# A change to a kernel

A Trainium2 kernel in raw Bass for eight cores. Each change is traced through the code before it is run; then its result is given, and at the end why.

## The inputs

From the reference program:

~~~python
kernel_name = 'mk_adj_preln_d2_adj_r2_20bb8a'
~~~

The reference program's inputs, by name, type and shape, before any split over the cores:

~~~text
x: float32 [8, 1024, 128]
adj: float32 [1024, 1024]
L0_gnn_Ws: float32 [3, 128, 128]
L0_gnn_bias: float32 [128]
L1_gnn_weight_1: float32 [128, 128, 7]
~~~

## The kernel

This version passes the check below.

~~~python
from contextlib import ExitStack
import concourse.bass as bass
from concourse import mybir
F32 = mybir.dt.float32
F16 = mybir.dt.float16
BF16 = mybir.dt.bfloat16
I32 = mybir.dt.int32
U8 = mybir.dt.uint8
ALU = mybir.AluOpType
ACT = mybir.ActivationFunctionType
AX = mybir.AxisListType
CORES = 8
P = 128
EXPONENT = 0x7F800000
ONE_ULP = 1 << 23
BIAS = 127
LEAST_DEGREE = 2.0 ** -45
PART_LOG = 14
PART = 2.0 ** PART_LOG
H_SCALE = 2.0 ** 11
ROW_ROOT = 32.5
EPS = 1e-5
SCALE_BYTE = 102.4
ROOT_BYTE = 94.9
HEAD = 5
BATCHES = ((0,), (1,), (2,), (3,), (4,), (5,), (6,), (7, 8))
def build(nc, x, adj_t, w0, bias, w1, out):
    _, M, F = x.shape
    N = M * P
    HALF = N // 2
    Q = M // 2
    with ExitStack() as ctx:
        def sb(name, shape, dt=F32):
            return ctx.enter_context(nc.sbuf_tensor(name, shape, dt))
        def sem(name):
            return ctx.enter_context(nc.semaphore(name))
        A32 = sb("A32", [P, M, M, P])
        ATh = sb("ATh", [P, M, M, P], F16)
        ATl = sb("ATl", [P, M, M, P], F16)
        AZh = sb("AZh", [P, M, P], F16)
        AZl = sb("AZl", [P, M, P], F16)
        A32z = sb("A32z", [P, P])
        x_in = sb("x_in", [P, M, F])
        xb = sb("xb", [P, M, F])
        xn = sb("xn", [P, M, F])
        x2 = sb("x2", [P, M, F])
        R0 = sb("R0", [P, M, F])
        G = sb("G", [P, M, F])
        HW = sb("HW", [P, M, 2, F])
        HV = sb("HV", [P, M, 4, F])
        XV = sb("XV", [P, M, F])
        R = sb("R", [P, M, F])
        result = sb("result", [P, M, F])
        Zh = [sb(f"Zh{i}", [P, M, F], F16) for i in range(2)]
        Zl = [sb(f"Zl{i}", [P, M, F], F16) for i in range(2)]
        hT = sb("hT", [P, N])
        hTh = sb("hTh", [P, N], F16)
        hTl = sb("hTl", [P, N], F16)
        wcat = [sb("w0_in", [P, 3, F]), sb("w1_in", [P, 7, F])]
        NB = [3, 4]
        Wh = sb("Wh", [P, NB[1] * F], F16)
        Wl = sb("Wl", [P, NB[1] * F], F16)
        bias_b = sb("bias_b", [P, F])
        ident = sb("ident", [P, P])
        ident_bf = sb("ident_bf", [P, P], BF16)
        ones_bf = sb("ones_bf", [P, P], BF16)
        ones_16 = sb("ones_16", [P, 1], F16)
        ones_rows_bf = sb("ones_rows_bf", [5, P], BF16)
        idle_src = sb("idle_src", [P, 4 * P], BF16)
        seed = sb("seed", [P, 1])
        first_root = sb("first_root", [P, 1])
        bn6 = sb("bn6", [P, M, 6])
        moments = sb("moments", [P, M, 2])
        var, sd, r0, nt, nt2, rstd, shift = (sb(n, [P, M]) for n in "var sd r0 nt nt2 rstd shift".split())
        gmax = sb("gmax", [P, M + 1])
        gmax_bf = gmax[:, :].bitcast(BF16).rearrange("p (m h) -> p m h", h=2)
        scale, back = (sb(n, [P, M + 1]) for n in "scale back".split())
        root_in, root, positive, rinv0, rinv, d0, d1, dinv, drho, dr2 = (
            sb(n, [P, M]) for n in "root_in root positive rinv0 rinv d0 d1 dinv drho dr2".split())
        zw0, zrow1, alpha0, alpha1, ev2, ev3, ev4 = (
            sb(n, [P, M]) for n in "zw0 zrow1 alpha0 alpha1 ev2 ev3 ev4".split())
        squares = sb("squares", [P, 5])
        squares_bf = squares[:, :].bitcast(BF16).rearrange("p (m h) -> p m h", h=2)
        frinv = sb("frinv", [P, 1])
        bcols, bcolp = sb("bcols", [P, 5]), sb("bcolp", [P, 5])
        bmax, bdiag, bound = sb("bmax", [5, 1]), sb("bdiag", [5, 5], BF16), sb("bound", [P, 5])
        wscale1, wback1, k0, c1k, dk = (
            sb(n, [P, 1]) for n in "wscale1 wback1 k0 c1k dk".split())
        c0, c0inv, c1, c1inv, c2, c2inv, c3, c3inv, c4, c4inv, grow, growp, growi, q2, q2p, q2i = (
            sb(n, [P, 1]) for n in
            "c0 c0inv c1 c1inv c2 c2inv c3 c3inv c4 c4inv grow growp growi q2 q2p q2i".split())
        def bank(name):
            return ctx.enter_context(nc.psum_tensor(name, [P, 512], F32))
        psY = [bank("psY0"), bank("psY1")]
        psT = [bank("psT0"), bank("psT1")]
        psW = [bank(f"psW{i}") for i in range(4)]
        Y_BANKS = (psY[0], psY[1], psW[0], psW[1], psW[2], psW[3], psT[0], psT[1])
        HW_BANKS = Y_BANKS[Q:]
        HV_BANKS = Y_BANKS[0:3]
        deg_ps = psY[0][:, 0:M]
        total_ps = psY[1][:, 0:M + 1]
        f_ps = psY[1][:, M + 1:M + 2]
        b_ps = psT[1][:, 0:P]
        x_landed = [sem(f"x_landed{a}") for a in range(2)]
        adj_landed = [sem(f"adj_landed{k}") for k in range(M)]
        (w0_landed, w1_landed, bias_landed, out_landed, consts, ident_made, dve_step, w0_ready, w1_ready,
         gram, gram_max, total, scaled, zeroed, at_hi, at_lo, at_lo_head, at_lo_last, zd_hi, zd_lo, diag_hi, diag_lo,
         ln_var, ln_sd, ln_shift, xn_first, xn_act, xn_pool, xn_dve, xT_done, hT_hi, hT_lo,
         w_hi, w_lo, w1_scaled, g_done, hw_done, hw_copied, g_copied, degrees, root_in_ready, root_ready, f_col, f_sum, z_scale,
         b_squares, b_roots, b_cols, b_row_ps, b_row, b_bc_ps, b_bound_read,
         z_hi, z_lo, y_done, r_made, r0_done, xb_done, x2_done, hv_ps, hv_copied, xv_made,
         result_made) = (sem(n) for n in """w0_landed w1_landed bias_landed out_landed consts ident_made dve_step w0_ready
         w1_ready gram gram_max total scaled zeroed at_hi at_lo at_lo_head at_lo_last zd_hi zd_lo diag_hi diag_lo
         ln_var ln_sd ln_shift xn_first xn_act xn_pool xn_dve xT_done hT_hi hT_lo
         w_hi w_lo w1_scaled g_done hw_done hw_copied g_copied degrees root_in_ready root_ready f_col f_sum z_scale
         b_squares b_roots b_cols b_row_ps b_row b_bc_ps b_bound_read
         z_hi z_lo y_done r_made r0_done xb_done x2_done hv_ps hv_copied xv_made result_made""".split())
        def half(a):
            return slice(a * HALF, (a + 1) * HALF)
        def node_tile(t):
            return slice(t * P, (t + 1) * P)
        def tiles(a):
            return range(a * Q, (a + 1) * Q)
        def in_bank(t):
            return slice((t % Q) * F, (t % Q + 1) * F)
        def g_tile(t):
            return psW[t // Q][:, in_bank(t)]
        def y_tile(p, t):
            if p == 2:
                return Y_BANKS[Q + t // 2][:, t % 2 * F:(t % 2 + 1) * F]
            return Y_BANKS[t][:, 0:F]
        def slot(r):
            return r
        def batch_of(r):
            return [i for i, b in enumerate(BATCHES) if slot(r) in b][0]
        def y_count(p, t):
            return p * M + t + 1
        def z_ready(p, k):
            return p * M + k + 1
        def r_count(p, t):
            return {0: 0, 2: M, 3: 2 * M}[p] + t + 1
        def upper_half(ap):
            return ap.bitcast(BF16).rearrange("p (i h) -> p i h", h=2)[:, :, 1]
        block = ctx.enter_context(nc.Block())
        @block.sync
        def _(sp):
            def load_block(r):
                sp.dma_start(A32[:, r, :, :].rearrange("p k i -> p (k i)"), adj_t[r]).then_inc(adj_landed[r], 16)
            sp.dma_start(x_in[:, 0:Q, :], x[:, 0:Q, :]).then_inc(x_landed[0], 16)
            sp.dma_start(x_in[:, Q:M, :], x[:, Q:M, :]).then_inc(x_landed[1], 16)
            load_block(0)
            sp.dma_start(wcat[0][:, :, :], w0).then_inc(w0_landed, 16)
            for r in range(1, M):
                load_block(r)
            sp.dma_start(wcat[1][:, :, :], w1).then_inc(w1_landed, 16)
            sp.dma_start(bias_b[:, :], bias.partition_broadcast(P)).then_inc(bias_landed, 16)
            for t in range(M):
                sp.wait_ge(result_made, t + 1)
                sp.dma_start(out[t], result[:, t, :]).then_inc(out_landed, 16)
            sp.wait_ge(out_landed, 16 * M)
        @block.gpsimd
        def _(pool):
            nc.gpsimd.memset(ident[:, :], 0.0).then_inc(ident_made, 1)
            pool.wait_ge(ident_made, 1)
            nc.gpsimd.affine_select(out=ident[:, :], in_=ident[:, :], compare_op=ALU.not_equal, fill=1.0, base=0,
                                    pattern=[[-1, P]], channel_multiplier=1).then_inc(ident_made, 1)
            def zero_diagonal(out_ap, in_ap, done):
                nc.gpsimd.affine_select(out=out_ap, in_=in_ap, compare_op=ALU.not_equal, fill=0.0, base=0,
                                        pattern=[[-1, P]], channel_multiplier=1).then_inc(done, 1)
            def zero_hi(r):
                pool.wait_ge(at_hi, r + 1)
                zero_diagonal(AZh[:, r, :], ATh[:, r, r, :], zd_hi)
            def zero_lo(r):
                pool.wait_ge(at_lo_head, r + 1)
                zero_diagonal(AZl[:, r, :], ATl[:, r, r, :], zd_lo)
            pool.wait_ge(w0_landed, 16)
            nc.gpsimd.tensor_tensor(wcat[0][:, 1, :], wcat[0][:, 1, :], wcat[0][:, 0, :], ALU.subtract).then_inc(w0_ready, 1)
            pool.wait_ge(w0_ready, 1)
            nc.gpsimd.tensor_scalar(wcat[0][:, 0, :], wcat[0][:, 0, :], 2.0, 1.0, ALU.mult, ALU.mult).then_inc(w0_ready, 1)
            for r in range(M - 1):
                zero_hi(r)
                if r == M - 3:
                    pool.wait_ge(adj_landed[M - 1], 16)
                    zero_diagonal(A32z[:, :], A32[:, M - 1, M - 1, :], zeroed)
                zero_lo(r)
            pool.wait_ge(z_lo, M)
            pool.wait_ge(w1_landed, 16)
            for k in range(3):
                nc.gpsimd.tensor_tensor(wcat[1][:, k, :], wcat[1][:, k, :], wcat[1][:, k + 4, :], ALU.add).then_inc(w1_ready, 1)
            pool.wait_ge(bias_landed, 16)
            for a in range(2):
                pool.wait_ge(x_landed[a], 16)
            for t in range(M):
                nc.gpsimd.tensor_tensor(xb[:, t, :], x_in[:, t, :], bias_b[:, :], ALU.add).then_inc(xb_done, 1)
                pool.wait_ge(xb_done, t + 1)
                pool.wait_ge(hw_copied, t // 2 + 1)
                nc.gpsimd.tensor_tensor(R0[:, t, :], xb[:, t, :], HW[:, t, 0, :], ALU.add).then_inc(r0_done, 1)
            for a in range(2):
                pool.wait_ge(ln_shift, 2 + a)
                t = tiles(a)[3]
                nc.gpsimd.tensor_scalar(xn[:, t, :], x2[:, t, :], rstd[:, t:t + 1], shift[:, t:t + 1],
                                        ALU.mult, ALU.add).then_inc(xn_pool, 1)
            for t in range(M):
                pool.wait_ge(x2_done, t + 1)
                pool.wait_ge(hv_copied, t + 1)
                nc.gpsimd.tensor_tensor(XV[:, t, :], x2[:, t, :], HV[:, t, 3, :], ALU.add).then_inc(xv_made, 1)
        @block.scalar
        def _(act):
            def deviation(call, s):
                act.wait_ge(ln_var, call + 1)
                nc.scalar.activation(sd[:, s], var[:, s], ACT.Sqrt).then_inc(ln_sd, 1)
            def normalise(call, src, ts):
                act.wait_ge(ln_shift, call + 1)
                for t in ts:
                    nc.scalar.activation(xn[:, t, :], src[:, t, :], ACT.Identity, scale=rstd[:, t:t + 1],
                                         bias=shift[:, t:t + 1]).then_inc(xn_act, 1)
            def adjacency_hi(r):
                act.wait_ge(adj_landed[r], 16)
                act.wait_ge(scaled, batch_of(r) + 1)
                if r == M - 1:
                    nc.scalar.activation(ATh[:, r, 0:r, :], A32[:, r, 0:r, :], ACT.Copy, scale=scale[:, slot(r):slot(r) + 1])
                    act.wait_ge(zeroed, 1)
                    nc.scalar.activation(AZh[:, r, :], A32z[:, :], ACT.Copy,
                                         scale=scale[:, slot(r):slot(r) + 1]).then_inc(at_hi, 1)
                else:
                    nc.scalar.activation(ATh[:, r, :, :], A32[:, r, :, :], ACT.Copy,
                                         scale=scale[:, slot(r):slot(r) + 1]).then_inc(at_hi, 1)
            def last_diagonal_hi():
                r = M - 1
                nc.scalar.activation(ATh[:, r, r, :], A32[:, r, r, :], ACT.Copy,
                                     scale=scale[:, slot(r):slot(r) + 1]).then_inc(diag_hi, 1)
            def transposed(call, ps):
                act.wait_ge(xT_done, call + 1)
                nc.scalar.activation(hT[:, half(call)], ps[:, :], ACT.Relu, scale=1 / H_SCALE).then_inc(hT_hi, 1)
            def transposed_hi(call, ps):
                act.wait_ge(xT_done, call + 1)
                nc.scalar.activation(hTh[:, half(call % 2)], ps[:, :], ACT.Relu).then_inc(hT_hi, 1)
            def weights_hi():
                act.wait_ge(w1_scaled, 1)
                act.wait_ge(w1_ready, 3)
                nc.scalar.activation(Wh[:, :], wcat[1][:, 0:NB[1], :].rearrange("p k o -> p (k o)"), ACT.Copy,
                                     scale=wscale1[:, :]).then_inc(w_hi, 1)
            def split_hi(p, k, src, s):
                nc.scalar.activation(Zh[p % 2][:, k, :], src, ACT.Copy, scale=s).then_inc(z_hi, 1)
            def g_to_sbuf(a):
                act.wait_ge(g_done, (a + 1) * Q)
                nc.scalar.activation(G[:, a * Q:(a + 1) * Q, :].rearrange("p t f -> p (t f)"), psW[a][:, :],
                                     ACT.Copy).then_inc(g_copied, 1)
            def hw_to_sbuf(i):
                act.wait_ge(hw_done, i + 1)
                ps = HW_BANKS[i][:, :].rearrange("p (t w f) -> p t w f", t=2, w=2)
                nc.scalar.activation(HW[:, 2 * i:2 * i + 2, :, :], ps, ACT.Copy).then_inc(hw_copied, 1)
            def hv_to_sbuf(t):
                act.wait_ge(hv_ps, t + 1)
                nc.scalar.activation(HV[:, t, :, :].rearrange("p v f -> p (v f)"), HV_BANKS[t % 3][:, :], ACT.Copy,
                                     scale=wback1[:, :]).then_inc(hv_copied, 1)
            act.wait_ge(consts, 7)
            nc.scalar.activation(first_root[:, :], seed[:, :], ACT.Sqrt)
            act.wait_ge(ident_made, 2)
            nc.scalar.activation(ident_bf[:, :], ident[:, :], ACT.Copy).then_inc(ident_made, 1)
            deviation(0, slice(0, M))
            adjacency_hi(0)
            normalise(0, x_in, range(3, 6))
            adjacency_hi(1)
            transposed(0, psW[2])
            adjacency_hi(2)
            normalise(0, x_in, range(6, 7))
            adjacency_hi(3)
            normalise(0, x_in, range(7, M))
            adjacency_hi(4)
            transposed(1, psW[3])
            adjacency_hi(5)
            adjacency_hi(6)
            adjacency_hi(7)
            g_to_sbuf(0)
            g_to_sbuf(1)
            last_diagonal_hi()
            act.wait_ge(root_in_ready, 1)
            nc.scalar.activation(root[:, :], root_in[:, :], ACT.Sqrt).then_inc(root_ready, 1)
            act.wait_ge(z_scale, 1)
            for k in range(M):
                act.wait_ge(g_copied, k // Q + 1)
                split_hi(0, k, G[:, k, :], zw0[:, k:k + 1])
            for i in range(Q):
                hw_to_sbuf(i)
            act.wait_ge(b_squares, 1)
            nc.scalar.activation(bcols[:, :], squares[:, :], ACT.Sqrt).then_inc(b_roots, 1)
            act.wait_ge(z_scale, 2)
            for t in range(M):
                act.wait_ge(r_made, r_count(0, t))
                split_hi(1, t, R[:, t, :], zrow1[:, t:t + 1])
                if t == Q - 1:
                    weights_hi()
            deviation(1, slice(0, Q))
            normalise(1, x2, tiles(0)[:1])
            transposed_hi(2, psW[0])
            act.wait_ge(z_scale, 3)
            hv_to_sbuf(0)
            deviation(2, slice(Q, M))
            act.wait_ge(hv_copied, 1)
            split_hi(2, 0, HV[:, 0, 0, :], c2[:, :])
            hv_to_sbuf(1)
            normalise(2, x2, tiles(1)[:1])
            act.wait_ge(hv_copied, 2)
            split_hi(2, 1, HV[:, 1, 0, :], c2[:, :])
            for t in range(2, M):
                hv_to_sbuf(t)
                act.wait_ge(hv_copied, t + 1)
                split_hi(2, t, HV[:, t, 0, :], c2[:, :])
                if t == 2:
                    transposed_hi(3, psW[1])
            for p, s in ((3, c3), (4, c4)):
                for t in range(M):
                    act.wait_ge(r_made, r_count(p - 1, t))
                    split_hi(p, t, R[:, t, :], s[:, :])
        @block.tensor
        def _(pe):
            def norm_transposes(call, ps):
                for t in tiles(call % 2):
                    last = nc.tensor.transpose(ps[:, in_bank(t)], xn[:, t, :], ident[:, :])
                last.then_inc(xT_done, 1)
            def gram_of(blocks, ps):
                for i, b in enumerate(blocks):
                    last = nc.tensor.matmul(ps, upper_half(b), upper_half(b), start=(i == 0), stop=(i == len(blocks) - 1))
                return last
            def gram_bank(s):
                b = [i for i, batch in enumerate(BATCHES) if s in batch][0]
                i = BATCHES[b].index(s)
                return psT[b % 2][:, i * P:(i + 1) * P]
            def adjacency_gram(r):
                pe.wait_ge(adj_landed[r], 16)
                gram_of([A32[:, r, k, :] for k in range(M)], gram_bank(slot(r))).then_inc(gram, 1)
            def batch_total(b):
                pe.wait_ge(gram_max, b + 1)
                if b > 0:
                    pe.wait_ge(scaled, b)
                s = slice(BATCHES[b][0], BATCHES[b][-1] + 1)
                nc.tensor.matmul(total_ps[:, s], ones_bf[:, :], gmax_bf[:, s, 1], start=True, stop=True).then_inc(total, 1)
            def state_weights(out_ps, t, blocks):
                pe.wait_ge(hT_hi, t // Q + 1)
                return nc.tensor.matmul(out_ps, hT[:, node_tile(t)], wcat[0][:, blocks, :].rearrange("p k o -> p (k o)"),
                                        start=True, stop=True)
            def split_degrees(r):
                others = [k for k in range(M) if k != r]
                pe.wait_ge(at_hi, r + 1)
                for k in others:
                    nc.tensor.matmul(deg_ps[:, r:r + 1], ATh[:, r, k, :], ones_16[:, :], start=(k == others[0]), stop=False)
                if r < M - 1:
                    pe.wait_ge(zd_hi, r + 1)
                nc.tensor.matmul(deg_ps[:, r:r + 1], AZh[:, r, :], ones_16[:, :], start=False, stop=False)
                if r < M - 1:
                    pe.wait_ge(zd_lo, r + 1)
                else:
                    pe.wait_ge(at_lo_last, 1)
                nc.tensor.matmul(deg_ps[:, r:r + 1], AZl[:, r, :], ones_16[:, :], start=False, stop=False)
                pe.wait_ge(at_lo, r + 1)
                for k in others:
                    last = nc.tensor.matmul(deg_ps[:, r:r + 1], ATl[:, r, k, :], ones_16[:, :], start=False,
                                            stop=(k == others[-1]))
                last.then_inc(degrees, 1)
            def keep_clock_up(ps, n):
                for _ in range(n):
                    nc.tensor.matmul(ps[:, :], ident_bf[:, :], idle_src[:, :], start=True, stop=True)
            def first_products(t):
                state_weights(g_tile(t), t, slice(0, 1)).then_inc(g_done, 1)
            def second_product(t):
                return state_weights(HW_BANKS[t // 2][:, t % 2 * 2 * F:(t % 2 + 1) * 2 * F], t, slice(1, 3))
            def second_products(i):
                second_product(2 * i)
                second_product(2 * i + 1).then_inc(hw_done, 1)
            def adjacency(p, t, k):
                if p < 2 and k == t:
                    return AZh[:, t, :], AZl[:, t, :]
                return ATh[:, t, k, :], ATl[:, t, k, :]
            def bank_free(p, t):
                if p == 0:
                    if t in (2, 3):
                        pe.wait_ge(g_copied, 2)
                    elif t >= Q:
                        pe.wait_ge(hw_copied, t - Q + 1)
                    if t == M - 1:
                        pe.wait_ge(b_bound_read, 1)
                elif p == 1:
                    pe.wait_ge(r_made, r_count(0, t))
                elif p == 2:
                    if t % 2 == 0:
                        pe.wait_ge(x2_done, t // 2 + Q + 1)
                elif p == 3:
                    if t < Q:
                        pe.wait_ge(hv_copied, M)
                        pe.wait_ge(hT_lo, 2)
                    else:
                        pe.wait_ge(r_made, r_count(2, (t - Q) * 2 + 1))
                else:
                    pe.wait_ge(r_made, r_count(3, t))
            def product(p, t, ks):
                z, zl = Zh[p % 2], Zl[p % 2]
                if ks[0] == 0:
                    bank_free(p, t)
                if p == 0 and ks[0] == 0:
                    pe.wait_ge(at_hi, t + 1)
                    pe.wait_ge(at_lo, t + 1)
                    pe.wait_ge(zd_hi, min(t + 1, M - 1))
                    pe.wait_ge(zd_lo, min(t + 1, M - 1))
                for k in ks:
                    first = k == 0 and (p != 2 or t % 2 == 0)
                    h, l = adjacency(p, t, k)
                    pe.wait_ge(z_hi, z_ready(p, k))
                    nc.tensor.matmul(y_tile(p, t), h, z[:, k, :], start=first, stop=False)
                    nc.tensor.matmul(y_tile(p, t), l, z[:, k, :], start=False, stop=False)
                    pe.wait_ge(z_lo, z_ready(p, k))
                    last = nc.tensor.matmul(y_tile(p, t), h, zl[:, k, :], start=False,
                                            stop=(k == M - 1 and (p != 2 or t % 2 == 1)))
                    if k == M - 1:
                        last.then_inc(y_done, 1)
            def hv_high_products(t):
                if t >= 3:
                    pe.wait_ge(hv_copied, t - 2)
                pe.wait_ge(w_lo, 1)
                pe.wait_ge(hT_hi, t // Q + 3)
                h, ps = hTh[:, node_tile(t)], HV_BANKS[t % 3][:, :]
                nc.tensor.matmul(ps, h, Wh[:, :], start=True, stop=False)
                nc.tensor.matmul(ps, h, Wl[:, :], start=False, stop=False)
            def hv_low_products(t):
                pe.wait_ge(hT_lo, t // Q + 1)
                nc.tensor.matmul(HV_BANKS[t % 3][:, :], hTl[:, node_tile(t)], Wh[:, :], start=False,
                                 stop=True).then_inc(hv_ps, 1)
            def hv_products(t):
                hv_high_products(t)
                hv_low_products(t)
            def column_of_product(k):
                for t in range(M):
                    if k == 0:
                        bank_free(2, t)
                    h, l = adjacency(2, t, k)
                    pe.wait_ge(z_hi, z_ready(2, k))
                    nc.tensor.matmul(y_tile(2, t), h, Zh[0][:, k, :], start=(k == 0 and t % 2 == 0), stop=False)
                    nc.tensor.matmul(y_tile(2, t), l, Zh[0][:, k, :], start=False, stop=False)
                for t in range(M):
                    h, l = adjacency(2, t, k)
                    pe.wait_ge(z_lo, z_ready(2, k))
                    nc.tensor.matmul(y_tile(2, t), h, Zl[0][:, k, :], start=False, stop=False)
            pe.wait_ge(ident_made, 3)
            pe.wait_ge(consts, 7)
            keep_clock_up(psW[0], 16)
            adjacency_gram(0)
            keep_clock_up(psW[0], 2)
            batch_total(0)
            keep_clock_up(psW[0], 4)
            adjacency_gram(1)
            keep_clock_up(psW[0], 3)
            batch_total(1)
            pe.wait_ge(xn_first, 1)
            pe.wait_ge(xn_act, 1)
            norm_transposes(0, psW[2])
            keep_clock_up(psW[0], 1)
            adjacency_gram(2)
            keep_clock_up(psW[0], 2)
            batch_total(2)
            keep_clock_up(psW[0], 2)
            pe.wait_ge(w0_ready, 2)
            first_products(0)
            adjacency_gram(3)
            split_degrees(0)
            batch_total(3)
            first_products(1)
            adjacency_gram(4)
            split_degrees(1)
            batch_total(4)
            first_products(2)
            first_products(3)
            adjacency_gram(5)
            pe.wait_ge(xn_act, 5)
            norm_transposes(1, psW[3])
            batch_total(5)
            split_degrees(2)
            adjacency_gram(6)
            gram_of([wcat[0][:, i, :] for i in range(NB[0])], gram_bank(M)).then_inc(gram, 1)
            split_degrees(3)
            batch_total(6)
            second_product(0)
            adjacency_gram(7)
            split_degrees(4)
            first_products(4)
            batch_total(7)
            first_products(5)
            first_products(6)
            first_products(7)
            split_degrees(5)
            second_product(1).then_inc(hw_done, 1)
            second_product(2)
            split_degrees(6)
            second_product(3).then_inc(hw_done, 1)
            split_degrees(7)
            second_product(4)
            second_product(5).then_inc(hw_done, 1)
            pe.wait_ge(f_col, 1)
            nc.tensor.matmul(f_ps, ones_bf[:, :], squares_bf[:, 1:2, 1], start=True, stop=True).then_inc(f_sum, 1)
            second_product(6)
            for t in (0, 1):
                product(0, t, [0])
            second_product(7).then_inc(hw_done, 1)
            for k in range(1, M):
                for t in (0, 1):
                    product(0, t, [k])
            product(0, 2, range(M))
            pe.wait_ge(hw_copied, Q)
            pe.wait_ge(w1_ready, 3)
            gram_of([wcat[1][:, i, :] for i in range(NB[1])], b_ps).then_inc(gram, 1)
            product(0, 3, range(M))
            pe.wait_ge(b_cols, 1)
            nc.tensor.matmul(b_ps[0:5, :], upper_half(bcolp[:, :]), ident_bf[:, :], start=True,
                             stop=True).then_inc(b_row_ps, 1)
            product(0, 4, range(M))
            pe.wait_ge(b_row, 1)
            nc.tensor.matmul(b_ps[:, 0:5], ones_rows_bf[:, :], bdiag[:, :], start=True, stop=True).then_inc(b_bc_ps, 1)
            product(0, 5, range(M))
            product(0, 6, range(M))
            product(0, 7, range(M))
            def product_behind(p, head, last):
                for k in range(M):
                    for t in range(head):
                        product(p, t, [k])
                for t in range(head, last):
                    product(p, t, range(M))
            product_behind(1, 3, M - 1)
            pe.wait_ge(xn_act, M - 2)
            pe.wait_ge(xn_dve, 1)
            pe.wait_ge(xn_pool, 1)
            norm_transposes(2, psW[0])
            product(1, M - 1, range(M))
            pe.wait_ge(diag_lo, 1)
            hv_high_products(0)
            hv_high_products(1)
            hv_low_products(0)
            hv_low_products(1)
            hv_products(2)
            hv_products(3)
            column_of_product(0)
            pe.wait_ge(xn_act, M - 1)
            pe.wait_ge(xn_dve, 2)
            pe.wait_ge(xn_pool, 2)
            norm_transposes(3, psW[1])
            column_of_product(1)
            column_of_product(2)
            hv_products(4)
            hv_products(5)
            hv_products(6)
            column_of_product(3)
            hv_products(7)
            column_of_product(4)
            for t in range(M):
                product(2, t, range(Q + 1, M))
            product_behind(3, 4, M)
            product_behind(4, 4, M)
        @block.vector
        def _(dve):
            steps = [0]
            def step(instruction):
                instruction.then_inc(dve_step, 1)
                steps[0] += 1
                return steps[0]
            def tile_statistics(t, src, made=0):
                if made:
                    dve.wait_ge(x2_done, made)
                return step(nc.vector.bn_stats(bn6[:, t, :], src[:, t, :]))
            def norm_variance(ts, statistics):
                for t, n in zip(ts, statistics):
                    dve.wait_ge(dve_step, n)
                    last = nc.vector.bn_aggr(moments[:, t, :], bn6[:, t, :])
                dve.wait_ge(dve_step, step(last))
                s = slice(ts[0], ts[-1] + 1)
                nc.vector.tensor_scalar(var[:, s], moments[:, s, 1], EPS, None, ALU.add).then_inc(ln_var, 1)
            def norm_factors(call, s):
                dve.wait_ge(ln_sd, call + 1)
                n = step(nc.vector.reciprocal(r0[:, s], sd[:, s]))
                dve.wait_ge(dve_step, n)
                n = step(nc.vector.tensor_tensor(nt[:, s], r0[:, s], var[:, s], ALU.mult))
                dve.wait_ge(dve_step, n)
                n = step(nc.vector.scalar_tensor_tensor(nt2[:, s], nt[:, s], -0.5 * H_SCALE, r0[:, s], ALU.mult, ALU.mult))
                dve.wait_ge(dve_step, n)
                n = step(nc.vector.scalar_tensor_tensor(rstd[:, s], nt2[:, s], 1.5 * H_SCALE, r0[:, s], ALU.add, ALU.mult))
                dve.wait_ge(dve_step, n)
                nc.vector.scalar_tensor_tensor(shift[:, s], moments[:, s, 0], -1.0, rstd[:, s], ALU.mult,
                                               ALU.mult).then_inc(ln_shift, 1)
            def normalise(src, ts, done=xn_dve):
                for t in ts:
                    last = nc.vector.tensor_scalar(xn[:, t, :], src[:, t, :], moments[:, t, 0:1], rstd[:, t:t + 1],
                                                   ALU.subtract, ALU.mult)
                last.then_inc(done, 1)
            def transposed_lo(call, ps):
                h = half(call % 2)
                dve.wait_ge(hT_hi, call + 1)
                nc.vector.scalar_tensor_tensor(hTl[:, h], ps[:, :], 0.0, hTh[:, h], ALU.max, ALU.subtract).then_inc(hT_lo, 1)
            def power_of_two(out_ap, in_ap):
                return step(nc.vector.tensor_scalar(out_ap.bitcast(I32), in_ap.bitcast(I32), EXPONENT, None, ALU.bitwise_and))
            def inverse_power(out_ap, pow_ap, log):
                return nc.vector.tensor_scalar(out_ap.bitcast(I32), pow_ap.bitcast(I32), -1.0,
                                               float((2 * BIAS + log) * ONE_ULP), ALU.mult, ALU.add)
            def root_byte(out_ap, in_ap, byte):
                top = out_ap.bitcast(U8).rearrange("p (m b) -> p m b", b=4)[:, :, 3]
                return nc.vector.tensor_scalar(top, in_ap.bitcast(I32), -(2.0 ** -25), byte, ALU.mult, ALU.add)
            def batch_maximum(b):
                dve.wait_ge(gram, sum(len(batch) for batch in BATCHES[:b + 1]))
                n = len(BATCHES[b])
                s = slice(BATCHES[b][0], BATCHES[b][-1] + 1)
                nc.vector.tensor_reduce(gmax[:, s], psT[b % 2][:, 0:n * P].rearrange("p (m i) -> p m i", m=n), AX.X,
                                        ALU.max).then_inc(gram_max, 1)
            def batch_scale(b):
                dve.wait_ge(total, b + 1)
                s = slice(BATCHES[b][0], BATCHES[b][-1] + 1)
                root_byte(scale[:, s], total_ps[:, s], SCALE_BYTE).then_inc(scaled, 1)
            def head_tiles(r):
                return slice(0, HEAD) if r < HEAD else slice(M - HEAD, M)
            def rest_tiles(r):
                return slice(HEAD, M) if r < HEAD else slice(0, M - HEAD)
            def low_part(r, ks):
                dve.wait_ge(at_hi, r + 1)
                return nc.vector.scalar_tensor_tensor(ATl[:, r, ks, :], A32[:, r, ks, :], scale[:, slot(r):slot(r) + 1],
                                                      ATh[:, r, ks, :], ALU.mult, ALU.subtract)
            def adjacency_lo_head(r):
                low_part(r, head_tiles(r)).then_inc(at_lo_head, 1)
            def adjacency_lo_rest(r):
                low_part(r, rest_tiles(r)).then_inc(at_lo, 1)
            def last_adjacency_lo():
                r = M - 1
                dve.wait_ge(at_hi, r + 1)
                nc.vector.scalar_tensor_tensor(AZl[:, r, :], A32z[:, :], scale[:, slot(r):slot(r) + 1], AZh[:, r, :], ALU.mult,
                                               ALU.subtract).then_inc(at_lo_last, 1)
                low_part(r, slice(0, r)).then_inc(at_lo, 1)
            def last_diagonal_lo():
                r = M - 1
                dve.wait_ge(diag_hi, 1)
                low_part(r, slice(r, M)).then_inc(diag_lo, 1)
            def weights_lo():
                dve.wait_ge(w_hi, 1)
                nc.vector.scalar_tensor_tensor(Wl[:, :], wcat[1][:, 0:NB[1], :].rearrange("p k o -> p (k o)"), wscale1[:, :],
                                               Wh[:, :], ALU.mult, ALU.subtract).then_inc(w_lo, 1)
            def split_lo(p, k, src, s):
                nc.vector.scalar_tensor_tensor(Zl[p % 2][:, k, :], src, s, Zh[p % 2][:, k, :], ALU.mult,
                                               ALU.subtract).then_inc(z_lo, 1)
            nc.vector.memset(seed[:, :], 1.0).then_inc(consts, 1)
            nc.vector.memset(scale[:, :], 0.0).then_inc(consts, 1)
            nc.vector.memset(frinv[:, :], 0.0).then_inc(consts, 1)
            nc.vector.memset(ones_bf[:, :], 1.0).then_inc(consts, 1)
            nc.vector.memset(ones_16[:, :], 1.0).then_inc(consts, 1)
            nc.vector.memset(ones_rows_bf[:, :], 1.0).then_inc(consts, 1)
            nc.vector.memset(idle_src[:, :], 0.0).then_inc(consts, 1)
            dve.wait_ge(x_landed[0], 16)
            statistics = [tile_statistics(t, x_in) for t in tiles(0)]
            dve.wait_ge(x_landed[1], 16)
            statistics += [tile_statistics(t, x_in) for t in tiles(1)]
            norm_variance(range(M), statistics)
            batch_maximum(0)
            dve.wait_ge(consts, 7)
            batch_scale(0)
            norm_factors(0, slice(0, M))
            dve.wait_ge(ln_shift, 1)
            normalise(x_in, range(0, 3), xn_first)
            batch_maximum(1)
            batch_scale(1)
            adjacency_lo_head(0)
            batch_maximum(2)
            adjacency_lo_rest(0)
            batch_scale(2)
            adjacency_lo_head(1)
            batch_maximum(3)
            adjacency_lo_rest(1)
            batch_scale(3)
            adjacency_lo_head(2)
            batch_maximum(4)
            adjacency_lo_rest(2)
            batch_scale(4)
            adjacency_lo_head(3)
            batch_maximum(5)
            adjacency_lo_rest(3)
            batch_scale(5)
            adjacency_lo_head(4)
            batch_maximum(6)
            adjacency_lo_rest(4)
            batch_scale(6)
            adjacency_lo_head(5)
            batch_maximum(7)
            adjacency_lo_rest(5)
            batch_scale(7)
            adjacency_lo_head(6)
            adjacency_lo_rest(6)
            dve.wait_ge(scaled, len(BATCHES))
            n_back = step(inverse_power(back[:, :], scale[:, :], 0))
            n_k0 = step(nc.vector.tensor_scalar(k0[:, :], scale[:, M:M + 1], 1 / 16, 2.0 ** 40, ALU.mult, ALU.min))
            last_adjacency_lo()
            dve.wait_ge(degrees, M)
            dve.wait_ge(dve_step, n_back)
            nc.vector.scalar_tensor_tensor(root_in[:, :], deg_ps, LEAST_DEGREE, back[:, 0:M], ALU.max,
                                           ALU.mult).then_inc(root_in_ready, 1)
            n_pos = step(nc.vector.tensor_scalar(positive[:, :], deg_ps, 0.0, None, ALU.is_gt))
            dve.wait_ge(root_in_ready, 1)
            n_inv = step(nc.vector.reciprocal(rinv0[:, :], root_in[:, :]))
            dve.wait_ge(dve_step, n_inv)
            n_rinv = step(nc.vector.tensor_tensor(rinv[:, :], rinv0[:, :], positive[:, :], ALU.mult))
            dve.wait_ge(dve_step, n_rinv)
            nc.vector.tensor_reduce(squares[:, 1:2], rinv[:, :], AX.X, ALU.max).then_inc(f_col, 1)
            dve.wait_ge(root_ready, 1)
            n = step(nc.vector.tensor_tensor(d0[:, :], root[:, :], rinv[:, :], ALU.mult))
            dve.wait_ge(dve_step, n)
            n = step(nc.vector.scalar_tensor_tensor(d1[:, :], root[:, :], -0.5, d0[:, :], ALU.mult, ALU.mult))
            dve.wait_ge(dve_step, n)
            step(nc.vector.scalar_tensor_tensor(dinv[:, :], d1[:, :], 1.5, d0[:, :], ALU.add, ALU.mult))
            dve.wait_ge(f_sum, 1)
            n_f = step(root_byte(frinv[:, :], f_ps, ROOT_BYTE))
            dve.wait_ge(dve_step, n_f)
            dve.wait_ge(dve_step, n_k0)
            nc.vector.tensor_scalar(zw0[:, :], dinv[:, :], frinv[:, :], k0[:, :], ALU.mult, ALU.mult).then_inc(z_scale, 1)
            for k in range(M):
                dve.wait_ge(z_hi, z_ready(0, k))
                split_lo(0, k, G[:, k, :], zw0[:, k:k + 1])
            n_c0 = step(nc.vector.tensor_scalar(c0[:, :], frinv[:, :], k0[:, :], None, ALU.mult))
            n_2 = step(nc.vector.tensor_tensor(drho[:, :], rinv[:, :], gmax[:, 0:M], ALU.mult))
            nc.vector.tensor_reduce(squares[:, 0:1], gmax[:, 0:M], AX.X, ALU.max)
            nc.vector.tensor_scalar(squares[:, 4:5], gmax[:, M:M + 1], 1.0, None, ALU.mult)
            dve.wait_ge(dve_step, n_c0)
            n_c0 = step(inverse_power(c0inv[:, :], c0[:, :], 0))
            dve.wait_ge(dve_step, n_2)
            n_2 = step(nc.vector.tensor_tensor(dr2[:, :], drho[:, :], rinv[:, :], ALU.mult))
            dve.wait_ge(dve_step, n_2)
            n_sq = step(nc.vector.tensor_reduce(squares[:, 2:3], dr2[:, :], AX.X, ALU.max))
            dve.wait_ge(dve_step, n_c0)
            n_alpha = step(nc.vector.scalar_tensor_tensor(alpha0[:, :], dinv[:, :], c0inv[:, :], back[:, 0:M],
                                                          ALU.mult, ALU.mult))
            dve.wait_ge(dve_step, n_alpha)
            def first_sum(t):
                dve.wait_ge(y_done, t + 1)
                dve.wait_ge(hw_copied, t // 2 + 1)
                nc.vector.scalar_tensor_tensor(R[:, t, :], y_tile(0, t), alpha0[:, t:t + 1], HW[:, t, 1, :],
                                               ALU.mult, ALU.subtract).then_inc(r_made, 1)
            def first_lo(t):
                dve.wait_ge(r_made, r_count(0, t))
                dve.wait_ge(z_hi, z_ready(1, t))
                split_lo(1, t, R[:, t, :], zrow1[:, t:t + 1])
            last_diagonal_lo()
            first_sum(0)
            first_sum(1)
            dve.wait_ge(gram, M + 2)
            dve.wait_ge(dve_step, n_sq)
            nc.vector.tensor_reduce(squares[:, 3:4], b_ps, AX.X, ALU.max).then_inc(b_squares, 1)
            first_sum(2)
            dve.wait_ge(b_roots, 1)
            nc.vector.tensor_scalar(bcolp[:, :].bitcast(I32), bcols[:, :].bitcast(I32), EXPONENT, None,
                                    ALU.bitwise_and).then_inc(b_cols, 1)
            dve.wait_ge(b_row_ps, 1)
            n = step(nc.vector.tensor_reduce(bmax[:, :], b_ps[0:5, :], AX.X, ALU.max))
            dve.wait_ge(dve_step, n)
            nc.vector.tensor_scalar(bdiag[:, :], ident_bf[0:5, 0:5], bmax[:, :], None, ALU.mult).then_inc(b_row, 1)
            first_sum(3)
            dve.wait_ge(b_bc_ps, 1)
            nc.vector.tensor_scalar(bound[:, :], b_ps[:, 0:5], 2.0, 2.0 ** -50, ALU.mult, ALU.max).then_inc(b_bound_read, 1)
            dve.wait_ge(b_bound_read, 1)
            n = step(nc.vector.tensor_scalar(grow[:, :], bound[:, 2:3], ROW_ROOT, 1.0, ALU.mult, ALU.add))
            n_dk = step(nc.vector.tensor_scalar(dk[:, :], bound[:, 1:2], bound[:, 4:5], None, ALU.mult))
            n_w = step(inverse_power(wscale1[:, :], bound[:, 3:4], PART_LOG + 1))
            dve.wait_ge(dve_step, n)
            n = power_of_two(growp[:, :], grow[:, :])
            dve.wait_ge(dve_step, n_dk)
            n_2 = step(inverse_power(c1k[:, :], dk[:, :], PART_LOG - 2))
            dve.wait_ge(dve_step, n)
            n = step(inverse_power(growi[:, :], growp[:, :], -1))
            dve.wait_ge(dve_step, n_2)
            dve.wait_ge(dve_step, n)
            n = step(nc.vector.tensor_scalar(c1[:, :], c1k[:, :], growi[:, :], None, ALU.mult))
            dve.wait_ge(dve_step, n)
            nc.vector.tensor_scalar(zrow1[:, :], dinv[:, :], c1[:, :], None, ALU.mult).then_inc(z_scale, 1)
            n_c1 = step(inverse_power(c1inv[:, :], c1[:, :], 0))
            nc.vector.tensor_scalar(wback1[:, :], bound[:, 3:4], 0.5 / (PART * H_SCALE), None, ALU.mult)
            dve.wait_ge(dve_step, n_w)
            nc.vector.tensor_scalar(q2[:, :], bound[:, 0:1], ROW_ROOT, 1.0, ALU.mult, ALU.add).then_inc(w1_scaled, 1)
            n = step(nc.vector.tensor_scalar(c2inv[:, :], bound[:, 3:4], 4 / PART, None, ALU.mult))
            dve.wait_ge(w1_scaled, 1)
            n_q = power_of_two(q2p[:, :], q2[:, :])
            dve.wait_ge(dve_step, n_c1)
            n_alpha = step(nc.vector.scalar_tensor_tensor(alpha1[:, :], dinv[:, :], c1inv[:, :], back[:, 0:M],
                                                          ALU.mult, ALU.mult))
            dve.wait_ge(dve_step, n)
            n = step(inverse_power(c2[:, :], c2inv[:, :], 0))
            nc.vector.tensor_scalar(ev2[:, :], back[:, 0:M], c2inv[:, :], None, ALU.mult)
            dve.wait_ge(dve_step, n_q)
            n_q = step(inverse_power(q2i[:, :], q2p[:, :], -1))
            n_3 = step(nc.vector.tensor_scalar(c3inv[:, :], c2inv[:, :], q2p[:, :], 2.0, ALU.mult, ALU.mult))
            dve.wait_ge(dve_step, n)
            dve.wait_ge(dve_step, n_q)
            n = step(nc.vector.tensor_scalar(c3[:, :], c2[:, :], q2i[:, :], None, ALU.mult))
            dve.wait_ge(dve_step, n_3)
            n_4 = step(nc.vector.tensor_scalar(c4inv[:, :], c3inv[:, :], q2p[:, :], 2.0, ALU.mult, ALU.mult))
            nc.vector.tensor_scalar(ev3[:, :], back[:, 0:M], c3inv[:, :], None, ALU.mult)
            dve.wait_ge(dve_step, n)
            nc.vector.tensor_scalar(c4[:, :], c3[:, :], q2i[:, :], None, ALU.mult).then_inc(z_scale, 1)
            dve.wait_ge(dve_step, n_4)
            n_ev = step(nc.vector.tensor_scalar(ev4[:, :], back[:, 0:M], c4inv[:, :], None, ALU.mult))
            for t in range(4):
                first_lo(t)
            first_sum(4)
            first_sum(5)
            for t in range(4, 6):
                first_lo(t)
            first_sum(6)
            first_sum(7)
            for t in range(6, M):
                first_lo(t)
            weights_lo()
            def second_state(t):
                dve.wait_ge(y_done, y_count(1, t))
                dve.wait_ge(r0_done, t + 1)
                nc.vector.scalar_tensor_tensor(x2[:, t, :], y_tile(1, t), alpha1[:, t:t + 1], R0[:, t, :],
                                               ALU.mult, ALU.add).then_inc(x2_done, 1)
                return tile_statistics(t, x2, t + 1)
            def hv_lo(t):
                dve.wait_ge(hv_copied, t + 1)
                dve.wait_ge(z_hi, z_ready(2, t))
                split_lo(2, t, HV[:, t, 0, :], c2[:, :])
            dve.wait_ge(dve_step, n_alpha)
            norm_variance(tiles(0), [second_state(t) for t in tiles(0)])
            norm_factors(1, slice(0, Q))
            normalise(x2, tiles(0)[1:3])
            statistics = [second_state(t) for t in tiles(1)[:3]]
            transposed_lo(2, psW[0])
            statistics += [second_state(t) for t in tiles(1)[3:]]
            norm_variance(tiles(1), statistics)
            norm_factors(2, slice(Q, M))
            dve.wait_ge(z_scale, 3)
            hv_lo(0)
            normalise(x2, tiles(1)[1:3])
            hv_lo(1)
            hv_lo(2)
            transposed_lo(3, psW[1])
            for t in range(3, M):
                hv_lo(t)
            dve.wait_ge(dve_step, n_ev)
            for p, v, ev, s in ((2, 1, ev2, c3), (3, 2, ev3, c4)):
                for t in range(M):
                    dve.wait_ge(y_done, y_count(p, t // 2 * 2 + 1 if p == 2 else t))
                    nc.vector.scalar_tensor_tensor(R[:, t, :], y_tile(p, t), ev[:, t:t + 1], HV[:, t, v, :], ALU.mult,
                                                   ALU.add).then_inc(r_made, 1)
                    if t > 0:
                        dve.wait_ge(z_hi, z_ready(p + 1, t - 1))
                        split_lo(p + 1, t - 1, R[:, t - 1, :], s[:, :])
                dve.wait_ge(z_hi, z_ready(p + 1, M - 1))
                split_lo(p + 1, M - 1, R[:, M - 1, :], s[:, :])
            for t in range(M):
                dve.wait_ge(y_done, y_count(4, t))
                dve.wait_ge(xv_made, t + 1)
                nc.vector.scalar_tensor_tensor(result[:, t, :], y_tile(4, t), ev4[:, t:t + 1], XV[:, t, :], ALU.mult,
                                               ALU.add).then_inc(result_made, 1)
_INS = ["x", "adj", "L0_gnn_Ws", "L0_gnn_bias", "L1_gnn_weight_1"]
def kernel(**inputs):
    import numpy as _np
    import concourse.bacc as _bacc
    from concourse import mybir as _mybir
    from concourse.bass_utils import run_bass_kernel_spmd as _run
    nc = _bacc.Bacc("TRN2", target_bir_lowering=False, num_devices=1)
    a = {n: _np.asarray(inputs[n]) for n in _INS}
    B, N, F = a["x"].shape
    M = N // P
    a["x"] = a["x"].reshape(B, M, P, F).transpose(0, 2, 1, 3)
    a["adj"] = a["adj"].reshape(M, P, M, P).transpose(0, 3, 2, 1)
    a["L0_gnn_Ws"] = a["L0_gnn_Ws"][[2, 0, 1]].transpose(1, 0, 2)
    a["L1_gnn_weight_1"] = a["L1_gnn_weight_1"].transpose(0, 2, 1)[:, [3, 2, 1, 0, 6, 5, 4]]
    a = {n: _np.ascontiguousarray(v) for n, v in a.items()}
    args = []
    for name in _INS:
        shape = a[name].shape[1:] if name == "x" else a[name].shape
        args.append(nc.dram_tensor(f"in_{name}_dram", shape, _mybir.dt.from_np(a[name].dtype), kind="ExternalInput").ap())
    args.append(nc.dram_tensor("out_0_dram", (M, P, F), _mybir.dt.float32, kind="ExternalOutput").ap())
    build(nc, *args)
    maps = [{f"in_{n}_dram": a[n][c] if n == "x" else a[n] for n in _INS} for c in range(CORES)]
    r = _run(nc, maps, core_ids=list(range(CORES)))
    return _np.stack([r.results[c]["out_0_dram"].reshape(N, F) for c in range(CORES)])
~~~

## The check

Each version is built for the chip and then run in the instruction-level simulator with its race detector on. The run must end, and the outputs must be finite and agree with the reference within bounds. A version can fail by a data race, a semaphore race, a deadlock, NaN or inf, wrong values, a read of memory that it has not written, or a refusal by the build. The simulator fills memory that was never written with NaN and refuses most reads of bytes that still belong to an earlier tile.

## Change 1, to the kernel above

~~~diff
--- before.py
+++ after.py
@@ -103,6 +103,7 @@
         b_ps = psT[1][:, 0:P]
         x_landed = [sem(f"x_landed{a}") for a in range(2)]
         adj_landed = [sem(f"adj_landed{k}") for k in range(M)]
+        adj_half = [sem(f"adj_half{i}") for i in range(2)]
         (w0_landed, w1_landed, bias_landed, out_landed, consts, ident_made, dve_step, w0_ready, w1_ready,
          gram, gram_max, total, scaled, zeroed, at_hi, at_lo, at_lo_head, at_lo_last, zd_hi, zd_lo, diag_hi, diag_lo,
          ln_var, ln_sd, ln_shift, xn_first, xn_act, xn_pool, xn_dve, xT_done, hT_hi, hT_lo,
@@ -150,8 +151,12 @@
             sp.dma_start(x_in[:, Q:M, :], x[:, Q:M, :]).then_inc(x_landed[1], 16)
             load_block(0)
             sp.dma_start(wcat[0][:, :, :], w0).then_inc(w0_landed, 16)
-            for r in range(1, M):
+            for r in range(1, M - 2):
                 load_block(r)
+            for r in (M - 2, M - 1):
+                for a in range(2):
+                    sp.dma_start(A32[:, r, a * Q:(a + 1) * Q, :].rearrange("p k i -> p (k i)"),
+                                 adj_t[r][:, a * Q:(a + 1) * Q, :].rearrange("p k i -> p (k i)")).then_inc((adj_half[r - M + 2], adj_landed[r])[a], 16)
             sp.dma_start(wcat[1][:, :, :], w1).then_inc(w1_landed, 16)
             sp.dma_start(bias_b[:, :], bias.partition_broadcast(P)).then_inc(bias_landed, 16)
             for t in range(M):
@@ -328,8 +333,17 @@
                 i = BATCHES[b].index(s)
                 return psT[b % 2][:, i * P:(i + 1) * P]
             def adjacency_gram(r):
-                pe.wait_ge(adj_landed[r], 16)
-                gram_of([A32[:, r, k, :] for k in range(M)], gram_bank(slot(r))).then_inc(gram, 1)
+                ps = gram_bank(slot(r))
+                if r >= M - 2:
+                    pe.wait_ge(adj_half[r - M + 2], 16)
+                else:
+                    pe.wait_ge(adj_landed[r], 16)
+                for k in range(M):
+                    if k == Q and r >= M - 2:
+                        pe.wait_ge(adj_landed[r], 16)
+                    b = upper_half(A32[:, r, k, :])
+                    last = nc.tensor.matmul(ps, b, b, start=(k == 0), stop=(k == M - 1))
+                last.then_inc(gram, 1)
             def batch_total(b):
                 pe.wait_ge(gram_max, b + 1)
                 if b > 0:
~~~

### Trace

1. The hunks in order.
 - Hunk 1 adds two semaphores, `adj_half0` and `adj_half1`.
 - Hunk 2 narrows `load_block` to r = 1..M-3. It loads blocks M-2 and M-1 as two DMAs each, into `A32[:, r, 0:Q, :]` and `A32[:, r, Q:M, :]`, signalling `adj_half[r - M + 2]` and `adj_landed[r]`.
 - Hunk 3 rewrites `adjacency_gram`: first wait on `adj_half` or `adj_landed`, a second wait at k == Q, and matmuls inline into `gram_bank(slot(r))` in `psT`.

2. Constants. `BATCHES` covers slots 0 to 8, slot 8 being the weight gram `gram_bank(M)`, so M = 8 and Q = 4. `in_bank` puts Q tiles of F columns in a 512-column bank, and `transpose` of a `[P, F]` tile lands in F columns beside `ident[P, P]`, giving F = 128.

3. Hunk 1. Are names and indices right? r = 6 gives `adj_half[0]`, r = 7 gives `adj_half[1]`, and the PE uses the same `r - M + 2`. The declared semaphores, two `x_landed`, eight `adj_landed` and several dozen named ones, stay under the 256 on the core, of which some are reserved.

4. Hunk 2, coverage. `load_block(0)` stays; `range(1, 6)` loads 1..5; the new loop loads 6 and 7. With a = 0 the slice is 0:4, with a = 1 it is 4:8. All 8 × 8 tiles of `A32` are written exactly once.

5. Hunk 2, shapes. The host reshapes adj to (8,128,8,128) and transposes it, so `adj_t[r]` is `[128, 8, 128]`. `adj_t[r][:, 0:4, :]` is `[128, 4, 128]` with k step 128 and i step 1, so k and i merge to `[128, 512]`. The destination `A32[:, r, 0:4, :]` has the same inner steps and merges to `[128, 512]`. Both are F32, so no cast arises on the SP queue. Partitions come from dim 0 alone. The bytes match: k of the source goes to k of the destination.

6. Hunk 2, semaphore values. `(adj_half[r - M + 2], adj_landed[r])[a]` gives each of the four DMAs its own semaphore, incremented once by 16. Every wait on them asks for 16, the full count. Can one wait be met by a different DMA's partial increments? The DMA page of the Trainium skill warns of that where in-flight DMAs share a semaphore; here none is shared.

7. The meaning of `adj_landed[6]` and `adj_landed[7]` has narrowed: they are now raised only by the DMAs of tiles 4..7. The DMA page says completion is not FIFO per issuing engine. To rely on no order between the two DMAs, every reader of `A32[:, 6 or 7, 0:4, :]` is to be found and tied to `adj_half`.

8. Reader PE, r = 6. It waits `adj_half[0] >= 16`, then k = 0..3 read tiles 0..3; at k = 4 it waits `adj_landed[6] >= 16`, then k = 4..7 read the rest. r = 7 is alike with `adj_half[1]`. For r = 0 the else branch waits on `adj_landed[0]`, and `k == Q and r >= M - 2` is false. Both halves are covered.

9. Reader ACT, `adjacency_hi(6)`: it waits `adj_landed[6]` and `scaled >= 7`, then reads all of `A32[:, 6, :, :]`. Nothing there names `adj_half[0]`. Does `scaled` carry it? The increments of `scaled` come from the DVE in order; the seventh is `batch_scale(6)`, which waits `total >= 7`. That increment is `batch_total(6)` on PE, which waits `gram_max >= 7`, which `batch_maximum(6)` raises after `gram >= 7`. PE raises `gram` in the order 0,1,2,3,4,5,6, then the weight gram, then 7, so seven means block 6's last matmul. That matmul follows `pe.wait_ge(adj_half[0], 16)` on the PE's stream, and matmuls complete in program order. The first half's landing precedes the read.

10. ACT, `adjacency_hi(7)`: `scaled >= 8` needs `batch_scale(7)`, then `total >= 8`, `gram_max >= 8`, and `gram >= 9`, the sum over all batches. The ninth increment is `adjacency_gram(7)`, issued after the weight gram. That gram begins behind `adj_half[1]`. So `A32[:, 7, 0:7, :]` is safe; tiles 4..6 also have the direct wait. `last_diagonal_hi` reads tile 7 later on the same queue, behind the same waits.

11. Pool, at r == 5: `pool.wait_ge(adj_landed[M - 1], 16)`, then `A32[:, 7, 7, :]`. Is tile 7 in the half that this semaphore now covers? 7 lies in 4:8, so the wait is direct. Had the semaphore been tied to a = 0, this read would have raced; `[a]` with a = 1 picks `adj_landed[r]`.

12. DVE, `low_part(6, …)`: `at_hi >= 7` comes from the ACT activation that step 9 ordered. `last_adjacency_lo` reads tiles 0..6 of block 7 after `at_hi >= 8`, raised by ACT after step 10's waits. `last_diagonal_lo` waits `diag_hi`. No DVE read is left open.

13. Hunk 3, accumulation. `start=(k == 0)`, `stop=(k == M - 1)`, operands `upper_half(A32[:, r, k, :])`, the `[128, 128]` BF16 view: the same matmuls as `gram_of` gave, with the increment on k = 7. Does the wait inside the group let another TensorE group clear bits in that bank? PE's stream is in order, so nothing is issued between k = 3 and k = 4. Bank re-use: block 6 goes to `psT[0]`, whose batch 4 readers finished by `gram_max >= 5` in `batch_total(4)`. Block 7 and slot 8 go to `psT[1]`, in columns 0:128 and 128:256, after `batch_total(5)` waited `gram_max >= 6`. The slot 8 group is closed before block 7 starts; its bits are cleared but its data stays.

14. Deadlock? The new PE waits depend on DMAs that SP issues with no wait before them; SP's first wait is `result_made`. No cycle can pass through them. Local `b` and `ps` shadow nothing used outside, and `gram_of` is still defined for the weights.

15. Weighing. No fault was found. The riskiest access is ACT's read of tiles 0..3 of block 6 without its own wait on `adj_half[0]`; `act.wait_ge(scaled, batch_of(r) + 1)` closes it through the gram chain. The forecast is that the version will pass.

Verdict before the run: it passes the check (chance of passing: 95 in 100).

### Result

The version passed the check. It also gave the right result on a Trainium2 chip.

## Why change 1 passed

A near version failed with a semaphore race:

~~~text
SemaphoreRace: PE (I-556) waits for semaphore $108 adj_landed6 >= 16, which can be met by SP (I-61) (incremented it to 16) and also by SP (I-62) (incremented it to 32): on hardware the wait may pass after either.
~~~

From that version to this one:

~~~diff
--- before.py
+++ after.py
@@ -104,4 +104,5 @@
         x_landed = [sem(f"x_landed{a}") for a in range(2)]
         adj_landed = [sem(f"adj_landed{k}") for k in range(M)]
+        adj_half = [sem(f"adj_half{i}") for i in range(2)]
         (w0_landed, w1_landed, bias_landed, out_landed, consts, ident_made, dve_step, w0_ready, w1_ready,
          gram, gram_max, total, scaled, zeroed, at_hi, at_lo, at_lo_head, at_lo_last, zd_hi, zd_lo, diag_hi, diag_lo,
@@ -156,5 +157,5 @@
                 for a in range(2):
                     sp.dma_start(A32[:, r, a * Q:(a + 1) * Q, :].rearrange("p k i -> p (k i)"),
-                                 adj_t[r][:, a * Q:(a + 1) * Q, :].rearrange("p k i -> p (k i)")).then_inc(adj_landed[r], 16)
+                                 adj_t[r][:, a * Q:(a + 1) * Q, :].rearrange("p k i -> p (k i)")).then_inc((adj_half[r - M + 2], adj_landed[r])[a], 16)
             sp.dma_start(wcat[1][:, :, :], w1).then_inc(w1_landed, 16)
             sp.dma_start(bias_b[:, :], bias.partition_broadcast(P)).then_inc(bias_landed, 16)
@@ -185,5 +186,5 @@
                 zero_hi(r)
                 if r == M - 3:
-                    pool.wait_ge(adj_landed[M - 1], 32)
+                    pool.wait_ge(adj_landed[M - 1], 16)
                     zero_diagonal(A32z[:, :], A32[:, M - 1, M - 1, :], zeroed)
                 zero_lo(r)
@@ -220,5 +221,5 @@
                                          bias=shift[:, t:t + 1]).then_inc(xn_act, 1)
             def adjacency_hi(r):
-                act.wait_ge(adj_landed[r], 32 if r >= M - 2 else 16)
+                act.wait_ge(adj_landed[r], 16)
                 act.wait_ge(scaled, batch_of(r) + 1)
                 if r == M - 1:
@@ -334,8 +335,11 @@
             def adjacency_gram(r):
                 ps = gram_bank(slot(r))
-                pe.wait_ge(adj_landed[r], 16)
+                if r >= M - 2:
+                    pe.wait_ge(adj_half[r - M + 2], 16)
+                else:
+                    pe.wait_ge(adj_landed[r], 16)
                 for k in range(M):
                     if k == Q and r >= M - 2:
-                        pe.wait_ge(adj_landed[r], 32)
+                        pe.wait_ge(adj_landed[r], 16)
                     b = upper_half(A32[:, r, k, :])
                     last = nc.tensor.matmul(ps, b, b, start=(k == 0), stop=(k == M - 1))
~~~

The split of blocks 6 and 7 lets PE start after half a block, so the easiest break is that early wait passing on the wrong half. In this version the two DMAs of a block raise different semaphores, `(adj_half[r - M + 2], adj_landed[r])[a]`. PE waits `adj_half[r - M + 2]` before tiles 0..3 and `adj_landed[r]` at `k == Q`. Each wait for 16 has one DMA behind it.

The near version raised `adj_landed[r]` by 16 from both DMAs and let PE start at 16. The message says just that for block 6: PE (I-556) waits for `adj_landed6 >= 16`, which SP (I-61) or SP (I-62) can meet. The DMA page of the Trainium skill supplies the rule: completion is not FIFO per issuing engine, and two in-flight DMAs on one semaphore can fill a count between them. PE could then have read tiles 0..3 before they landed.

ACT, which names only `adj_landed`, still gets the first half: its `act.wait_ge(scaled, batch_of(r) + 1)` follows the `gram` increment of that block, which stands behind `adj_half`. Pool also names only `adj_landed[M - 1]`, but it reads tile 7 alone, which lies in the half that this semaphore covers.

The trace in hindsight. The forecast was right. Step 6 decided it: each of the four DMAs has its own semaphore, and every wait asks for its full 16. Steps 9 and 10 closed the indirect readers; recounted, block 6 is the seventh `gram` increment and block 7 the ninth, after the weight gram, matching `scaled >= 7` and `scaled >= 8`. Step 15 ranked ACT's indirect read as riskiest, while the near failure lay at PE's early wait, which steps 6 and 8 had closed. The pass bears out steps 13 and 14: the gram with a wait inside it gave right values and nothing hung. No step rested on left-out lines.

To carry over. When one load is split into two DMAs so that a consumer can start on the first part, check that any increment of the early wait's semaphore that the wait does not count is ordered after the wait or after the increments that it counts, and that every reader of the first part that names only the other semaphore is ordered behind the first part too.
